# A change to a kernel

A Trainium2 kernel in raw Bass. Each change is traced through the code before it is run; then its result is given, and at the end why.

## The inputs

From the reference program:

~~~python
kernel_name = 'mk_prb_d1_jaxref_r8_1775c2'
~~~

The reference program's inputs, by name, type and shape:

~~~text
L0_attn_hidden_states: float32 [8, 256, 128]
L0_attn_Wq: float32 [128, 128]
L0_attn_Wf: float32 [128, 128]
L0_attn_Wi: float32 [128, 128]
L0_attn_g_weight: float32 [128]
L0_attn_Wo: float32 [128, 128]
L0_ffn_centroids: float32 [8, 128]
L0_ffn_Wp: float32 [128, 128]
L0_ffn_bp: float32 [128]
L0_ffn_W1: float32 [8, 128, 512]
L0_ffn_b1: float32 [8, 512]
L0_ffn_W2: float32 [8, 512, 128]
L0_ffn_b2: float32 [8, 128]
~~~

## The kernel

This version passes the check below. Parts that the changes do not touch are left out, as marked.

~~~python
from contextlib import ExitStack
import numpy as np
import concourse.bass as bass
from concourse import mybir
F32 = mybir.dt.float32
F32R = mybir.dt.float32r
I32 = mybir.dt.int32
U32 = mybir.dt.uint32
ALU = mybir.AluOpType
ACT = mybir.ActivationFunctionType
AX = mybir.AxisListType
P = 128
def gla_and_routed_experts(
    nc: bass.Bass,
    x_in: bass.AP,
    wq_in: bass.AP,
    wf_in: bass.AP,
    wi_in: bass.AP,
    gw_in: bass.AP,
    wo_in: bass.AP,
    cent_in: bass.AP,
    wp_in: bass.AP,
# ... lines 23 to 28 left out
):
    BATCH, T, D = x_in.shape
    H = 8
    DK = D // H
    E, _, F = w1_in.shape
    N = BATCH * T
    NB = N // P
    GB = 2
    G = BATCH // GB
    GT = GB * T
    BPG = GT // P
    TOPK = 2
    TILES = (N * TOPK + E * (P - 1)) // P
    FC = F // P
    RING = 4
    BANK = 512
    TP = T + 2
    LN_EPS = RMS_EPS = 1e-5
    MAX_NORM, BALL_EPS, NORM_CAP = 0.95, 1e-7, 0.99
    ARG_MIN = float(np.float32(1.0) + np.float32(BALL_EPS))
    FAR = 1e30
    RSQRT_GUESS = float(0x5F3759DF)
    NEWTON = 3
    RMS_STEPS = 3 + 3 * NEWTON
    QUERIES_AT = 3
    ROUTING_EACH = 2
    WARM = (24, 2, 2)
    RANK_AT = 10
    QSCALE = float(DK) ** -0.5
    assert D == P and GB == 2 and GT == BANK and F == BANK and TILES == 39 and DK * H == D
    ROWS_OUT = TOPK * N
    xs_dram = nc.dram_tensor("rows_by_expert", (TILES * P, D + 1), F32).ap()
    ys_dram = nc.dram_tensor("expert_rows_out", (ROWS_OUT, D), F32).ap()
    with ExitStack() as ctx:
        def sb(name, shape, dt=F32):
            return ctx.enter_context(nc.sbuf_tensor(name, shape, dt))
        def sem(name):
            return ctx.enter_context(nc.semaphore(name))
        pair = [ctx.enter_context(nc.psum_tensor(f"pair{i}", [P, GB, BANK], F32)) for i in range(2)]
        bank = [pair[i // 2][:, i % 2, :] for i in range(4)]
        bank += [ctx.enter_context(nc.psum_tensor(f"bank{i}", [P, BANK], F32)) for i in range(4, 8)]
        x_sb = sb("x_sb", [P, NB, D])
        xn = sb("xn", [P, NB, D + 1])
        xn_t = sb("xn_t", [P, G, GT])
        acc = x_sb
        stats = sb("stats", [P, NB, 6])
        mean_var = sb("mean_var", [P, NB, 2])
        var = sb("var", [P, NB])
# ... lines 77 to 93 left out
        before = sb("before", [P, P])
        head_ones = sb("head_ones", [P, D])
        spread = sb("spread", [P, DK, D], F32R)
        gather = sb("gather", [P, DK, D])
        no_rows = sb("no_rows", [P, D + 1])
        iota_e = sb("iota_e", [P, E])
        iota_e8 = sb("iota_e8", [P, E])
        tile_row = sb("tile_row", [1, TILES])
        not_first = sb("not_first", [P, E, NB])
        q_t = sb("q_t", [P, G, GT])
        gate = sb("gate", [P, BATCH, TP])
        v_t = sb("v_t", [P, BATCH, TP + 1])
        dv_f = sb("dv_f", [P, 2, GB, TP])
        dv_hi = sb("dv_hi", [P, BATCH, TP], F32R)
        dv_lo = sb("dv_lo", [P, BATCH, TP], F32R)
        sig_q = sb("sig_q", [P, 2, GT])
        state = sb("state", [P, 4, GB, TP])
        qstate = sb("qstate", [P, 2, GT])
        q_v = sb("q_v", [P, GT])
        o_t = sb("o_t", [P, GT])
# ... lines 114 to 136 left out
        cnt_i = sb("cnt_i", [P, 2, E], I32)
        pad_f = sb("pad_f", [P, 3, E])
        pos_f = sb("pos_f", [P, TOPK, NB])
        pos = sb("pos", [P, TOPK, NB], U32)
        own_f = sb("own_f", [1, TILES, E])
        own_s = sb("own_s", [1, 2, TILES])
        own = sb("own", [1, TILES + 1], I32)
        xs = [sb(f"xs{i}", [P, D + 1]) for i in range(RING)]
        place = [sb(f"place{i}", [P, 1], U32) for i in range(RING)]
# ... lines 146 to 161 left out
        s_dve = sem("s_dve")
# ... lines 163 to 170 left out
        s_rp = sem("s_rp")
        s_gate = sem("s_gate")
        s_v = sem("s_v")
        s_sigq = sem("s_sigq")
        s_q = sem("s_q")
        s_dvf = sem("s_dvf")
        s_dvh = sem("s_dvh")
        s_dvl = sem("s_dvl")
        s_gwo = sem("s_gwo")
        s_cp = sem("s_cp")
        s_cpt = sem("s_cpt")
        s_cpe = sem("s_cpe")
        s_route = sem("s_route")
        s_rank = sem("s_rank")
        s_pos = sem("s_pos")
        s_own = sem("s_own")
        s_sent = sem("s_sent")
        s_vb = sem("s_vb")
        s_again = sem("s_again")
        s_scan = sem("s_scan")
        s_qs = sem("s_qs")
        s_red = sem("s_red")
        s_qsum = sem("s_qsum")
        s_qv = sem("s_qv")
        s_ot = sem("s_ot")
        s_osq = sem("s_osq")
        s_ms = sem("s_ms")
        s_att = sem("s_att")
        s_rms = sem("s_rms")
        s_acc = sem("s_acc")
        s_xs = [sem(f"s_xs{i}") for i in range(RING)]
        s_place = sem("s_place")
        s_w1 = sem("s_w1")
        s_b1t = sem("s_b1t")
        s_b1 = sem("s_b1")
        s_b1in = sem("s_b1in")
        s_ids = sem("s_ids")
        s_tr = sem("s_tr")
        s_xst = sem("s_xst")
        s_l1 = sem("s_l1")
        s_hb = sem("s_hb")
        s_hg = sem("s_hg")
        s_l2 = sem("s_l2")
        s_yb = sem("s_yb")
        s_ys = [sem(f"s_ys{i}") for i in range(RING)]
        s_yg = [sem(f"s_yg{g}") for g in range(G)]
        s_ysc = sem("s_ysc")
        s_ysum = sem("s_ysum")
        s_fin = sem("s_fin")
        s_out = sem("s_out")
        x_rows = x_in.rearrange("b t d -> (b t) d").rearrange("(n p) d -> p n d", p=P)
        out_rows = out.rearrange("b t d -> (b t) d").rearrange("(n p) d -> p n d", p=P)
        LAG = 3
        ROUNDS = (TILES - LAG) // RING
        assert ROUNDS * RING + LAG == TILES
        serial = iter(range(1 << 20))
        block = ctx.enter_context(nc.Block())
        @block.sync
        def _(sp):
            for g in range(G):
                sp.dma_start(x_sb[:, g * BPG:(g + 1) * BPG, :], x_rows[:, g * BPG:(g + 1) * BPG, :]).then_inc(s_x[g], 16)
                if g == 0:
                    sp.dma_start(cent[:], cent_in).then_inc(s_cent, 16)
            sp.dma_start(b1_rows[:], b1_in.rearrange("e (c p) -> (e c) p", p=P)).then_inc(s_b1in, 16)
            sp.wait_ge(s_zero, 1)
            sp.dma_start(xs_dram.rearrange("(n p) d -> p n d", p=P),
                         no_rows[:].unsqueeze(1).to_broadcast([P, TILES, D + 1])).then_inc(s_zfill, 16)
            sp.dma_start(wo[:], wo_in).then_inc(s_wo, 16)
            sp.dma_start(gw[:], gw_in.rearrange("(p o) -> p o", o=1)).then_inc(s_wo, 16)
            sp.dma_start(w1[:], w1_in.rearrange("e d f -> d e f")).then_inc(s_wexp, 16)
            sp.dma_start(w2[:].rearrange("p e (c d) -> p e c d", c=FC),
                         w2_in.rearrange("e (c p) d -> p e c d", p=P)).then_inc(s_wexp, 16)
            sp.dma_start(b2[:].rearrange("p e f -> p (e f)"),
                         b2_in.rearrange("e f -> (e f)").partition_broadcast(P)).then_inc(s_wexp, 16)
            def load_rows(t, u):
                sp.dma_start(xs[u][:], xs_dram[bass.ds(t * P, P), :]).then_inc(s_xs[u], 16)
            sp.wait_ge(s_sent, 16 * TOPK * NB)
            for t in range(RING):
                load_rows(t, t)
            with sp.Fori(1, ROUNDS) as i:
                for u in range(RING):
# ... lines 252 to 254 left out
                    load_rows(t, u)
            for t in range(RING * ROUNDS, TILES):
                sp.wait_ge(s_tr, t - RING + 1)
                sp.wait_ge(s_place, t - RING + 1)
                load_rows(t, t % RING)
            for u in range(RING):
                sp.wait_ge(s_ys[u], 16 * len(range(u, TILES, RING)))
            ys_rows = ys_dram.rearrange("(k n p) d -> p k n d", k=TOPK, p=P)
            for g in range(G):
# ... lines 264 to 271 left out
            sp.wait_ge(s_out, 16 * G)
        @block.gpsimd
        def _(pool):
            step = [0]
            def link(ins):
                step[0] += 1
                ins.then_inc(s_const, 1)
                pool.wait_ge(s_const, step[0])
            nc.gpsimd.memset(ones[:], 1.0).then_inc(s_const, 1)
            step[0] += 1
            link(nc.gpsimd.memset(ident[:], 0.0))
            link(nc.gpsimd.affine_select(out=ident[:], in_=ident[:], compare_op=ALU.not_equal, fill=1.0,
                                         base=0, pattern=[[-1, P]], channel_multiplier=1))
            link(nc.gpsimd.memset(v_t[:, :, 0:1], 0.0))
            link(nc.gpsimd.memset(v_t[:, :, T + 1:TP + 1], 0.0))
            link(nc.gpsimd.memset(gate[:, :, 0:1], 0.0))
            link(nc.gpsimd.memset(gate[:, :, T + 1:TP], 0.0))
            link(nc.gpsimd.memset(no_rows[:, 0:D], 0.0))
            nc.gpsimd.memset(no_rows[:, D:D + 1].bitcast(I32), ROWS_OUT).then_inc(s_zero, 1)
            link(nc.gpsimd.affine_select(out=before[:], in_=ones[:], compare_op=ALU.is_gt, fill=0.0,
                                         base=0, pattern=[[1, P]], channel_multiplier=-1))
            link(nc.gpsimd.iota(iota_e[:], [[1, E]], base=0, channel_multiplier=0, allow_small_or_imprecise_dtypes=True))
            link(nc.gpsimd.iota(iota_e8[:], [[1, E]], base=E, channel_multiplier=0, allow_small_or_imprecise_dtypes=True))
            link(nc.gpsimd.iota(tile_row[:], [[P, TILES]], base=0, channel_multiplier=0, allow_small_or_imprecise_dtypes=True))
            link(nc.gpsimd.memset(not_first[:], 1.0))
            link(nc.gpsimd.memset(not_first[:, :, 0], 0.0))
            ho = head_ones[:].rearrange("p (h d) -> p h d", h=H)
            link(nc.gpsimd.affine_select(out=ho, in_=ones[:].rearrange("p (h d) -> p h d", h=H), compare_op=ALU.is_ge,
                                         fill=0.0, base=0, pattern=[[-DK, H], [0, DK]], channel_multiplier=1))
            link(nc.gpsimd.affine_select(out=ho, in_=ho, compare_op=ALU.is_ge,
                                         fill=0.0, base=DK - 1, pattern=[[DK, H], [0, DK]], channel_multiplier=-1))
            link(nc.gpsimd.affine_select(out=gather[:].rearrange("p j (h d) -> p j h d", h=H),
                                         in_=ho.unsqueeze(1).to_broadcast([P, DK, H, DK]),
                                         compare_op=ALU.is_equal, fill=0.0, base=0,
                                         pattern=[[1, DK], [0, H], [-1, DK]], channel_multiplier=0))
            link(nc.gpsimd.memset(spread_f, 0.0))
            link(nc.gpsimd.affine_select(out=spread[:].rearrange("p j (h d) -> p j h d", h=H),
                                         in_=spread_f.rearrange("p j (h d) -> p j h d", h=H),
                                         compare_op=ALU.not_equal, fill=1.0, base=0,
                                         pattern=[[-1, DK], [-DK, H], [0, DK]], channel_multiplier=1))
            for g in range(G):
                bs = slice(g * GB, (g + 1) * GB)
                pool.wait_ge(s_v, g + 1)
                nc.gpsimd.tensor_tensor(dv_f[:, g % 2], v_t[:, bs, 0:TP], v_t[:, bs, 1:TP + 1], ALU.subtract).then_inc(s_dvf, 1)
                pool.wait_ge(s_dvf, g + 1)
                pool.wait_ge(s_dvh, g + 1)
                nc.gpsimd.tensor_tensor(dv_lo[:, bs, :], dv_f[:, g % 2], dv_hi[:, bs, :].bitcast(F32), ALU.subtract).then_inc(s_dvl, 1)
            pool.wait_ge(s_xn, G)
            for k in range(TOPK):
                if k > 0:
                    pool.wait_ge(s_sent, 16 * k * NB)
                nc.gpsimd.iota(xn[:, :, D].bitcast(I32), [[P, NB]], base=k * N, channel_multiplier=1).then_inc(s_ids, 1)
                pool.wait_ge(s_ids, k + 1)
                if k == 0:
                    pool.wait_ge(s_pos, 1)
                    pool.wait_ge(s_zfill, 16)
                for n in range(NB):
                    nc.gpsimd.indirect_dma_start(
                        out=xs_dram, out_offset=bass.IndirectOffsetOnAxis(ap=pos[:, k, n:n + 1], axis=0),
                        in_=xn[:, n, :], in_offset=None).then_inc(s_sent, 16)
            last_row = pool.alloc_register("last_row")
            limit = pool.alloc_register("limit")
            pool.reg_mov(last_row, ROWS_OUT - 1)
            def return_rows(t, u):
                pool.wait_ge(s_yb, t + 1)
                pool.reg_add(limit, last_row, 0)
                nc.gpsimd.indirect_dma_start(
                    out=ys_dram, out_offset=bass.IndirectOffsetOnAxis(ap=place_y[u][:, 0:1], axis=0),
                    in_=yb[u][:], in_offset=None, bounds_check=pool.snap(limit, min_val=0, max_val=ROWS_OUT - 1), oob_is_err=False).then_inc(s_ys[u], 16)
            with pool.Fori(0, ROUNDS) as i:
                for u in range(RING):
                    return_rows(RING * i + u, u)
            for t in range(RING * ROUNDS, TILES):
                return_rows(t, t % RING)
            pool.wait_ge(s_acc, G - 1)
            for g in range(G):
                ns = slice(g * BPG, (g + 1) * BPG)
                pool.wait_ge(s_ysc, g + 1)
                nc.gpsimd.tensor_tensor(y_rows[:, 0, ns, :], y_rows[:, 0, ns, :], y_rows[:, 1, ns, :], ALU.add).then_inc(s_ysum, 1)
                pool.wait_ge(s_ysum, g + 1)
                nc.gpsimd.tensor_tensor(acc[:, ns, :], acc[:, ns, :], y_rows[:, 0, ns, :], ALU.add).then_inc(s_fin, 1)
        IDENT, EDGES, CONSTS = 3, 7, 19
        TURN_BANK = (0, 1, 2, 3)
        PP_BANK = (6, 4, 6, 4)
        I_F_Q_BANKS = ((3, 4, 5),) + ((6, 6, 6),) * (G - 1)
        @block.scalar
        def _(act):
# ... lines 359 to 363 left out
            def channel_major(g):
                act.wait_ge(s_xtp, g + 1)
                nc.scalar.copy(xn_t[:, g, :], bank[TURN_BANK[g]][:]).then_inc(s_xnt, 1)
            def routing_projection(g):
                act.wait_ge(s_wproj, 16 * 5)
                act.wait_ge(s_pp, g + 1)
                if g >= 2:
                    act.wait_ge(s_rp, g - 1)
                nc.scalar.activation(xp_t[:, g % 2], bank[PP_BANK[g]][:], ACT.Identity, bias=bp[:, 0:1])
                nc.scalar.activation(xp_sq[:, g % 2], bank[PP_BANK[g]][:], ACT.Square, bias=bp[:, 0:1]).then_inc(s_xp, 1)
            def attention_projections(g):
                bs = slice(g * GB, (g + 1) * GB)
                b_i, b_f, b_q = I_F_Q_BANKS[g]
                act.wait_ge(s_ip, g + 1)
                if g == 0:
                    act.wait_ge(s_const, EDGES)
                nc.scalar.copy(v_t[:, bs, 1:T + 1], bank[b_i][:].rearrange("p (b t) -> p b t", b=GB)).then_inc(s_v, 1)
                act.wait_ge(s_fp, g + 1)
                nc.scalar.activation(gate[:, bs, 1:T + 1], bank[b_f][:].rearrange("p (b t) -> p b t", b=GB),
                                     ACT.Sigmoid).then_inc(s_gate, 1)
                act.wait_ge(s_dvf, g + 1)
                nc.scalar.copy(dv_hi[:, bs, :], dv_f[:, g % 2]).then_inc(s_dvh, 1)
                act.wait_ge(s_qp, g + 1)
                if g >= 2:
                    act.wait_ge(s_q, g - 1)
                nc.scalar.activation(sig_q[:, g % 2], bank[b_q][:], ACT.Sigmoid).then_inc(s_sigq, 1)
            channel_major(0)
# ... lines 391 to 400 left out
            def attention(g):
                act.wait_ge(s_ot, g + 1)
                nc.scalar.activation(o_sq[:], o_t[:], ACT.Square).then_inc(s_osq, 1)
            def turn(s, u):
                act.wait_ge(s_tr, s + 1)
                nc.scalar.copy(xs_t[u % 2][:], bank[5 - u % 2][:, 0:P]).then_inc(s_xst, 1)
            def gelu(t, u):
                act.wait_ge(s_hb, t + 1)
                nc.scalar.activation(hg[u], hb[u % 2][:], ACT.Gelu).then_inc(s_hg, 1)
# ... lines 410 to 420 left out
            def steps(i):
                for u in range(RING):
                    s = RING * i + LAG + u
                    act.wait_ge(s_l1, s - 1)
                    turn(s, (LAG + u) % RING)
                    if not isinstance(s, int) or s > 4:
                        act.wait_ge(s_l2, s - 4)
                    gelu(s - 1, (LAG + u - 1) % RING)
            steps(0)
            with act.Fori(1, ROUNDS) as i:
                steps(i)
            act.wait_ge(s_l2, TILES - 4)
            gelu(TILES - 1, (TILES - 1) % RING)
            for g in range(G):
                act.wait_ge(s_yg[g], 16 * TOPK)
# ... lines 436 to 441 left out
        def _(pe):
            def keep_busy(b, n):
                for _ in range(n):
                    nc.tensor.matmul(bank[b][:, BANK - P:BANK], ones[:], ones[:], start=True, stop=True)
# ... lines 446 to 448 left out
            def turn_group(g):
                pe.wait_ge(s_xn, g + 1)
                for j in range(BPG):
                    last = nc.tensor.transpose(bank[TURN_BANK[g]][:, j * P:(j + 1) * P], xn[:, g * BPG + j, 0:D], ident[:])
                last.then_inc(s_xtp, 1)
            def distances(g):
                pe.wait_ge(s_xp, g + 1)
                for j in range(BPG):
                    c = (g * BPG + j) * 2 * E
                    nc.tensor.matmul(bank[7][:, c:c + E], xp_t[:, g % 2, j * P:(j + 1) * P], cp_t[:], start=True, stop=True)
                    last = nc.tensor.matmul(bank[7][:, c + E:c + E + 1], xp_sq[:, g % 2, j * P:(j + 1) * P],
                                            ones[:, 0:1], start=True, stop=True)
                last.then_inc(s_rp, 1)
# ... lines 462 to 472 left out
            def routing_product(g):
                pe.wait_ge(s_xnt, g + 1)
                nc.tensor.matmul(bank[PP_BANK[g]][:], wp[:], xn_t[:, g, :], start=True, stop=True).then_inc(s_pp, 1)
# ... lines 476 to 489 left out
            def projections():
                for g in range(1, G):
                    for w, b, done, used, n in zip((wi, wf, wq), I_F_Q_BANKS[g], (s_ip, s_fp, s_qp), (s_q, s_v, s_gate), (g, g + 1, g + 1)):
                        pe.wait_ge(used, n)
                        nc.tensor.matmul(bank[b][:], w[:], xn_t[:, g, :], start=True, stop=True).then_inc(done, 1)
                        yield
            def ranks():
                pe.wait_ge(s_route, 1)
                pe.wait_ge(s_qv, 1)
                chosen = r_big[9][:].rearrange("p n e -> p (n e)")
                nc.tensor.matmul(bank[5][:, 0:NB * E], before[:], chosen, start=True, stop=True)
                nc.tensor.matmul(bank[5][:, NB * E:2 * NB * E], ones[:], chosen, start=True, stop=True).then_inc(s_rank, 1)
            def spread_v(g, j, done=s_vb):
                for b in range(GB):
                    rows = [d[:, bass.ds(g * GB + b, 1), :].rearrange("p o t -> p (o t)") for d in (dv_hi, dv_lo)]
                    ps = bank[2 * (j % 2) + b][:, BANK - TP:BANK] if b == 0 else bank[2 * (j % 2) + b][:, 0:TP]
                    nc.tensor.matmul(ps, spread[:, j, :], rows[0], start=True, stop=False)
                    last = nc.tensor.matmul(ps, spread[:, j, :], rows[1], start=False, stop=True)
                last.then_inc(done, 1)
            def project():
                for j in range(BPG):
                    last = nc.tensor.matmul(bank[6][:, j:j + 1], o_sq[:, j * P:(j + 1) * P], ones[:, 0:1], start=True, stop=True)
                last.then_inc(s_ms, 1)
                for j in range(BPG):
                    last = nc.tensor.matmul(bank[7][:, j * D:(j + 1) * D], o_t[:, j * P:(j + 1) * P], gwo[:],
                                            start=True, stop=True)
                last.then_inc(s_att, 1)
            later = projections()
            def attention(g, first, last):
                if first:
                    pe.wait_ge(s_q, 1)
                nc.tensor.matmul(bank[5][:], head_ones[:], q_t[:, bass.ds(g, 1), :].rearrange("p o t -> p (o t)"),
                                 start=True, stop=True).then_inc(s_qsum, 1)
                for j in range(DK):
                    if j + 3 < DK or not last:
                        if first and j + 3 == DK:
                            pe.wait_ge(s_dvl, G)
                        pe.wait_ge(s_scan, g * DK + j + 2)
                        if j + 3 < DK:
                            spread_v(g, j + 3)
                        else:
                            spread_v(g + 1, j + 3 - DK)
                    pe.wait_ge(s_qs, g * DK + j + 1)
                    if j == 0 and not first:
                        pe.wait_ge(s_ot, g)
                    nc.tensor.matmul(bank[4][:], gather[:, j, :], qstate[:, j % 2], start=(j == 0),
                                     stop=(j == DK - 1)).then_inc(s_red, 1)
                    if j == 1 and not first and not last:
                        pe.wait_ge(s_osq, g)
                        project()
                    if first:
                        next(later, None)
                    if j == RANK_AT and first:
                        ranks()
            pe.wait_ge(s_const, CONSTS)
            pe.wait_ge(s_dvl, 1)
            spread_v(0, 0)
            distances(2)
            pe.wait_ge(s_xnt, G)
            spread_v(0, 1)
            distances(3)
            pe.wait_ge(s_scan, 1)
            spread_v(0, 2)
            attention(0, True, False)
            pe.wait_ge(s_pos, 1)
            pe.wait_ge(s_q, G)
            pe.wait_ge(s_gwo, 1)
            with pe.Fori(1, G - 1) as g:
                attention(g, False, False)
            def turn(s, u):
                nc.tensor.transpose(bank[5 - u % 2][:, 0:P], xs[u][:, 0:D], ident[:]).then_inc(s_tr, 1)
            def layer1(t, u):
                pe.wait_ge(s_xst, t + 1)
                pe.wait_ge(s_w1, t + 1)
                for c in range(FC):
                    last = nc.tensor.matmul(bank[2 + u % 2][:, c * P:(c + 1) * P], w1_now[u % 2][:, c * P:(c + 1) * P],
                                            xs_t[u % 2][:], start=True, stop=True)
                last.then_inc(s_l1, 1)
            def layer2(t, u, e):
                pe.wait_ge(s_hg, t + 1)
                for c in range(FC):
                    last = nc.tensor.matmul(bank[u % 2][:, 0:D], hg[u][:, c * P:(c + 1) * P],
                                            w2[:, bass.ds(e, 1), c * D:(c + 1) * D].rearrange("p o f -> p (o f)"),
                                            start=(c == 0), stop=(c == FC - 1))
                last.then_inc(s_l2, 1)
            def experts(t, n):
                regs = [pe.alloc_register(f"expert_{k}_{next(serial)}") for k in range(n)]
                pe.load(regs, own[0:1, bass.ds(t, n)])
                return [pe.snap(r, min_val=0, max_val=E - 1) for r in regs]
            pe.wait_ge(s_wexp, 48)
            pe.wait_ge(s_own, 1)
# ... lines 581 to 592 left out
            def steps(i):
                ex = experts(RING * i, RING)
                for u in range(RING):
# ... lines 596 to 601 left out
                    layer1(s - 1, b)
                    if not isinstance(s, int) or s > 4:
                        pe.wait_ge(s_yb, s - 4)
                    layer2(s - 3, c, ex[u])
            steps(0)
            with pe.Fori(1, ROUNDS) as i:
                steps(i)
            ex = experts(TILES - 3, 3)
            pe.wait_ge(s_hb, TILES - 2)
            layer1(TILES - 1, (TILES - 1) % RING)
            for t in range(TILES - 3, TILES):
                pe.wait_ge(s_yb, t - 1)
                layer2(t, t % RING, ex[t - TILES + 3])
            pe.wait_ge(s_yb, TILES)
            pe.wait_ge(s_acc, G - 1)
            spread_v(G - 1, 1, s_again)
# ... lines 618 to 622 left out
        def _(dve):
            chain = [0]
            def link(ins):
                chain[0] += 1
                ins.then_inc(s_dve, 1)
                dve.wait_ge(s_dve, chain[0])
            V = nc.vector
            def rsqrt(y, x, t):
                yield V.tensor_scalar(t.bitcast(I32), x.bitcast(I32), 1, None, ALU.logical_shift_right)
                yield V.tensor_scalar(y.bitcast(I32), t.bitcast(I32), -1.0, RSQRT_GUESS, ALU.mult, ALU.add)
                for _ in range(NEWTON):
                    yield V.tensor_tensor(t, y, y, ALU.mult)
                    yield V.scalar_tensor_tensor(out=t, in0=t, scalar=-0.5, in1=x, op0=ALU.mult, op1=ALU.mult)
                    yield V.scalar_tensor_tensor(out=y, in0=t, scalar=1.5, in1=y, op0=ALU.add, op1=ALU.mult)
            def layernorm(first, last, between):
                for g in range(first, last):
                    dve.wait_ge(s_x[g], 16)
                    for n in range(g * BPG, (g + 1) * BPG):
                        ins = V.bn_stats(stats[:, n, :], x_sb[:, n, :])
                        if first > 0 and n < last * BPG - 1:
                            next(between, None)
                ns = slice(first * BPG, last * BPG)
                link(ins)
                for n in range(first * BPG, last * BPG):
                    ins = V.bn_aggr(mean_var[:, n, :], stats[:, n, :])
                link(ins)
                link(V.tensor_scalar(var[:, ns], mean_var[:, ns, 1], LN_EPS, None, ALU.add))
                for ins in rsqrt(rstd[:, ns], var[:, ns], halves[:, ns]):
                    n = settled(ins)
                    next(between, None)
                    dve.wait_ge(s_dve, n)
                for g in range(first, last):
                    for n in range(g * BPG, (g + 1) * BPG):
                        ins = V.tensor_scalar(xn[:, n, 0:D], x_sb[:, n, :], mean_var[:, n, 0:1], rstd[:, n:n + 1],
                                              ALU.subtract, ALU.mult)
                    ins.then_inc(s_xn, 1)
            def settled(ins):
                chain[0] += 1
                ins.then_inc(s_dve, 1)
                return chain[0]
            def centroids():
                dve.wait_ge(s_cent, 16)
                n = settled(V.tensor_tensor(cent_sq[:], cent[:], cent[:], ALU.mult))
                yield
                dve.wait_ge(s_dve, n)
                n = settled(V.tensor_reduce(cent_s[:, 0:1], cent_sq[:], AX.X, ALU.add))
                yield
                dve.wait_ge(s_dve, n)
                for ins in rsqrt(cent_s[:, 2:3], cent_s[:, 0:1], cent_s[:, 1:2]):
                    n = settled(ins)
                    yield
                    dve.wait_ge(s_dve, n)
                n = settled(V.tensor_scalar(cent_s[:, 3:4], cent_s[:, 2:3], MAX_NORM, 1.0, ALU.mult, ALU.min))
                yield
                dve.wait_ge(s_dve, n)
                V.tensor_scalar(cent_p[:], cent[:], cent_s[:, 3:4], None, ALU.mult).then_inc(s_cp, 1)
                yield
                yield
# ... lines 681 to 690 left out
                dve.wait_ge(s_b1t, 1)
                n = settled(V.tensor_scalar(c_n2[:], bank[7][:, E:2 * E], NORM_CAP, None, ALU.min))
                yield
                dve.wait_ge(s_dve, n)
# ... lines 695 to 697 left out
            def queries(g):
                dve.wait_ge(s_sigq, g + 1)
                V.scalar_tensor_tensor(out=q_t[:, g, :], in0=bank[I_F_Q_BANKS[g][2]][:], scalar=QSCALE, in1=sig_q[:, g % 2],
                                       op0=ALU.mult, op1=ALU.mult).then_inc(s_q, 1)
            fill = centroids()
            layernorm(0, 1, fill)
# ... lines 704 to 707 left out
            def tok(i):
                return r_tok[i][:].unsqueeze(2).to_broadcast([P, NB, E])
            def exp(a):
                return a[:].unsqueeze(1).to_broadcast([P, NB, E])
            def routing():
                dve.wait_ge(s_rp, G)
# ... lines 714 to 720 left out
                for ins in rsqrt(r_tok[1][:], r_tok[0][:], r_tok[2][:]):
                    n = settled(ins)
                    yield
                    dve.wait_ge(s_dve, n)
                n = settled(V.tensor_scalar(r_tok[2][:], r_tok[1][:], MAX_NORM, 1.0, ALU.mult, ALU.min))
                yield
                dve.wait_ge(s_dve, n)
# ... lines 728 to 733 left out
                dve.wait_ge(s_dve, n)
                n = settled(V.tensor_scalar(r_tok[5][:], r_tok[4][:], NORM_CAP, None, ALU.min))
                yield
                dve.wait_ge(s_dve, n)
# ... lines 738 to 746 left out
                dve.wait_ge(s_dve, n)
                n = settled(V.tensor_scalar(r_big[4][:], r_big[3][:], BALL_EPS, None, ALU.add))
                yield
                dve.wait_ge(s_dve, n)
# ... lines 751 to 762 left out
                for k in range(TOPK):
                    n = settled(V.tensor_reduce(m12[:, k, :], arg[:], AX.X, ALU.min))
                    yield
                    dve.wait_ge(s_dve, n)
                    n = settled(V.tensor_tensor(r_big[2][:], arg[:], m12[:, k, :].unsqueeze(2).to_broadcast([P, NB, E]), ALU.is_equal))
                    yield
                    dve.wait_ge(s_dve, n)
                    n = settled(V.scalar_tensor_tensor(out=r_big[3][:], in0=r_big[2][:], scalar=-float(E), in1=exp(iota_e8),
                                                op0=ALU.mult, op1=ALU.add))
                    yield
                    dve.wait_ge(s_dve, n)
                    n = settled(V.tensor_reduce(r_tok[7][:], r_big[3][:], AX.X, ALU.min))
                    yield
                    dve.wait_ge(s_dve, n)
# ... lines 777 to 796 left out
            def weights():
                n = settled(V.tensor_scalar(u_a[:], m12[:], 1.0, None, ALU.subtract))
                yield
                dve.wait_ge(s_dve, n)
# ... lines 801 to 818 left out
                dve.wait_ge(s_dve, n)
                n = settled(V.tensor_scalar(r_tok[1][:], r_tok[0][:], 1.0, None, ALU.add))
                yield
                dve.wait_ge(s_dve, n)
# ... lines 823 to 828 left out
            def places(hot):
# ... lines 830 to 839 left out
                V.tensor_tensor(exc[:], inc[:], tot[:], ALU.subtract)
                n = settled(V.tensor_scalar(cnt_i[:, 0, :], inc[:, :, NB - 1], float(P - 1), None, ALU.add))
                yield
                dve.wait_ge(s_dve, n)
                SH = P.bit_length() - 1
                n = settled(V.tensor_scalar(cnt_i[:, 1, :], cnt_i[:, 0, :], SH, SH, ALU.logical_shift_right, ALU.logical_shift_left))
                yield
                dve.wait_ge(s_dve, n)
                n = settled(V.tensor_copy(pad_f[:, 0, :], cnt_i[:, 1, :]))
                yield
                dve.wait_ge(s_dve, n)
                n = settled(V.tensor_tensor_scan(pad_f[:, 1, :], ones[:, 0:E], pad_f[:, 0, :], 0.0, ALU.mult, ALU.add))
                yield
                dve.wait_ge(s_dve, n)
                n = settled(V.tensor_tensor(pad_f[:, 2, :], pad_f[:, 1, :], pad_f[:, 0, :], ALU.subtract))
                yield
                dve.wait_ge(s_dve, n)
                n = settled(V.tensor_tensor(tot[:], exc[:], pad_f[:, 2, :].unsqueeze(2).to_broadcast([P, E, NB]), ALU.add))
                yield
                dve.wait_ge(s_dve, n)
                n = settled(V.tensor_tensor(inc[:], rank, tot[:], ALU.add))
                yield
                dve.wait_ge(s_dve, n)
                for k in range(TOPK):
                    n = settled(V.tensor_tensor(r_big[2][:], hot[k][:], inc[:].rearrange("p e n -> p n e"), ALU.mult))
                    yield
                    dve.wait_ge(s_dve, n)
                    n = settled(V.tensor_reduce(pos_f[:, k, :], r_big[2][:], AX.X, ALU.add))
                    yield
                    dve.wait_ge(s_dve, n)
                V.tensor_copy(pos[:], pos_f[:]).then_inc(s_pos, 1)
                n = settled(V.tensor_tensor(own_f[:], pad_f[0:1, 1, :].unsqueeze(1).to_broadcast([1, TILES, E]),
                                     tile_row[:].unsqueeze(2).to_broadcast([1, TILES, E]), ALU.is_le))
                yield
                dve.wait_ge(s_dve, n)
                n = settled(V.tensor_reduce(own_s[:, 0, :], own_f[:], AX.X, ALU.add))
                yield
                dve.wait_ge(s_dve, n)
                n = settled(V.tensor_scalar(own_s[:, 1, :], own_s[:, 0, :], float(E - 1), None, ALU.min))
                yield
                dve.wait_ge(s_dve, n)
                V.tensor_copy(own[:, 0:TILES], own_s[:, 1, :]).then_inc(s_own, 1)
            def scans(g, j):
                n = g * DK + j
                dve.wait_ge(s_vb, n + 1)
                if not isinstance(n, int) or n >= 4:
                    dve.wait_ge(s_qs, n - 3)
                V.tensor_tensor_scan(state[:, j % 4].rearrange("p b t -> p (b t)"),
                                     gate[:, bass.ds(g * GB, GB), :].rearrange("p b t -> p (b t)"),
                                     pair[j % 2][:].rearrange("p b t -> p (b t)")[:, BANK - TP:BANK + TP], 0.0, ALU.mult, ALU.add).then_inc(s_scan, 1)
            def times_q(g, j):
                n = g * DK + j
                dve.wait_ge(s_scan, n + 1)
                if not isinstance(n, int) or n >= 2:
                    dve.wait_ge(s_red, n - 1)
                V.tensor_tensor(qstate[:, j % 2].rearrange("p (b t) -> p b t", b=GB), state[:, j % 4, :, 1:T + 1],
                                q_t[:, bass.ds(g, 1), :].rearrange("p o (b t) -> p (o b) t", b=GB),
                                ALU.mult).then_inc(s_qs, 1)
            def finish(g):
                done = RMS_STEPS * g
                dve.wait_ge(s_ms, g + 1)
                V.tensor_scalar(rms[:, 0, :], bank[6][:, 0:BPG], 1.0 / D, RMS_EPS, ALU.mult, ALU.add).then_inc(s_rms, 1)
                yield
                dve.wait_ge(s_rms, done + 1)
                for k, ins in enumerate(rsqrt(rms[:, 1, :], rms[:, 0, :], rms[:, 2, :])):
                    ins.then_inc(s_rms, 1)
                    yield
                    dve.wait_ge(s_rms, done + k + 2)
                dve.wait_ge(s_att, g + 1)
                for j in range(BPG):
                    n = bass.ds(g * BPG + j, 1)
                    ins = V.scalar_tensor_tensor(out=acc[:, n, :].rearrange("p o d -> p (o d)"), in0=bank[7][:, j * D:(j + 1) * D],
                                                 scalar=rms[:, 1, j:j + 1], in1=x_sb[:, n, :].rearrange("p o d -> p (o d)"),
                                                 op0=ALU.mult, op1=ALU.add)
                ins.then_inc(s_acc, 1)
            def add_up(g):
                dve.wait_ge(s_red, (g + 1) * DK)
                dve.wait_ge(s_qv, g + 1)
                V.tensor_tensor(o_t[:], bank[4][:], q_v[:], ALU.add).then_inc(s_ot, 1)
            def attention(g, first, last, between, start, each):
                for j in range(DK):
                    if j + 1 < DK:
                        scans(g, j + 1)
                    elif not last:
                        if first:
                            dve.wait_ge(s_gate, G)
                        scans(g + 1, 0)
                    if j == 0 and not first and not last:
                        add_up(g - 1)
                    if j >= start:
                        for _ in range(each):
                            next(between, None)
                    times_q(g, j)
                    if first and j % 3 == 0 and QUERIES_AT <= j < QUERIES_AT + 3 * (G - 1):
                        queries((j - QUERIES_AT) // 3 + 1)
                    if j >= start:
                        for _ in range(each):
                            next(between, None)
                    if j == 1:
                        if not first:
                            dve.wait_ge(s_ot, g)
                        dve.wait_ge(s_qsum, g + 1)
                        V.tensor_tensor(q_v[:].rearrange("p (b t) -> p b t", b=GB), bank[5][:].rearrange("p (b t) -> p b t", b=GB),
                                        v_t[:, bass.ds(g * GB, GB), 2:T + 2], ALU.mult).then_inc(s_qv, 1)
                for _ in between:
                    pass
            dve.wait_ge(s_gate, 1)
            scans(0, 0)
            attention(0, True, False, routing(), 0, ROUTING_EACH)
            with dve.Fori(1, G - 1) as g:
                attention(g, False, False, finish(g - 1), 2, 1)
            def take_weights(t, u, e):
                V.tensor_copy(w1_now[u % 2][:], w1[:, bass.ds(e, 1), :].rearrange("p o f -> p (o f)")).then_inc(s_w1, 1)
            def take_places(t, u):
                V.tensor_copy(place[u][:], xs[u][:, D:D + 1].bitcast(U32)).then_inc(s_place, 1)
            def bias1(t, u, e):
                dve.wait_ge(s_l1, t + 1)
                V.tensor_tensor(hb[u % 2][:].rearrange("p (c t) -> p c t", c=FC), bank[2 + u % 2][:].rearrange("p (c t) -> p c t", c=FC),
                                b1[:, bass.ds(e, 1), :].rearrange("p o c -> p (o c)").unsqueeze(2).to_broadcast([P, FC, P]),
                                ALU.add).then_inc(s_hb, 1)
            def bias2(t, u, e):
                dve.wait_ge(s_place, t + 1)
                V.tensor_copy(place_y[u][:], place[u][:])
                dve.wait_ge(s_l2, t + 1)
                V.tensor_tensor(yb[u][:], bank[u % 2][:, 0:D], b2[:, bass.ds(e, 1), :].rearrange("p o f -> p (o f)"), ALU.add).then_inc(s_yb, 1)
            def experts(t, n):
                regs = [dve.alloc_register(f"expert_{k}_{next(serial)}") for k in range(n)]
                dve.load(regs, own[0:1, bass.ds(t, n)])
                return [dve.snap(r, min_val=0, max_val=E - 1) for r in regs]
            dve.wait_ge(s_wexp, 48)
            dve.wait_ge(s_own, 1)
            ex = experts(0, 3)
            take_weights(0, 0, ex[0])
            take_weights(1, 1, ex[1])
            for t in range(3):
                dve.wait_ge(s_xs[t], 16)
                take_places(t, t)
            add_up(G - 2)
            bias1(0, 0, ex[0])
            take_weights(2, 2, ex[2])
            bias1(1, 1, ex[1])
            last_finish = finish(G - 2)
            def between(i):
                if isinstance(i, int):
                    next(last_finish, None)
            def steps(i):
                ex = experts(RING * i, RING + LAG)
                for u in range(RING):
                    s = RING * i + LAG + u
                    a, b, c = (LAG + u) % RING, (LAG + u - 1) % RING, u
                    dve.wait_ge(s_l1, s - 1)
                    between(i)
                    take_weights(s, a, ex[u + LAG])
                    between(i)
                    dve.wait_ge(s_hg, s - 2)
                    bias1(s - 1, b, ex[u + LAG - 1])
                    dve.wait_ge(s_xs[a], 16 * (i + (LAG + u) // RING + 1))
                    if not isinstance(s, int) or s > 3:
                        dve.wait_ge(s_yb, s - 3)
                    between(i)
                    take_places(s, a)
                    if not isinstance(i, int):
                        dve.wait_ge(s_ys[c], 16 * i)
                    bias2(s - 3, c, ex[u])
                    between(i)
            steps(0)
            with dve.Fori(1, ROUNDS) as i:
                steps(i)
            ex = experts(TILES - 3, 3)
            dve.wait_ge(s_hg, TILES - 2)
            bias1(TILES - 1, (TILES - 1) % RING, ex[2])
            for t in range(TILES - 3, TILES):
                dve.wait_ge(s_ys[t % RING], 16 * (t // RING))
                bias2(t, t % RING, ex[t - TILES + 3])
            dve.wait_ge(s_again, 2)
            attention(G - 1, False, True, iter(()), DK, 0)
            add_up(G - 1)
            dve.wait_ge(s_fin, G)
            for _ in finish(G - 1):
                pass
_INS = ["L0_attn_hidden_states", "L0_attn_Wq", "L0_attn_Wf", "L0_attn_Wi", "L0_attn_g_weight", "L0_attn_Wo",
        "L0_ffn_centroids", "L0_ffn_Wp", "L0_ffn_bp", "L0_ffn_W1", "L0_ffn_b1", "L0_ffn_W2", "L0_ffn_b2"]
def kernel(**inputs):
# ... lines 1023 to 1028 left out
    for name in _INS:
        a = _np.ascontiguousarray(inputs[name])
        arrays[f"in_{name}_dram"] = a
        args.append(nc.dram_tensor(f"in_{name}_dram", a.shape, _mybir.dt.from_np(a.dtype), kind="ExternalInput").ap())
    shape = inputs["L0_attn_hidden_states"].shape
    args.append(nc.dram_tensor("out_0_dram", shape, _mybir.dt.float32, kind="ExternalOutput").ap())
    gla_and_routed_experts(nc, *args)
    r = _run(nc, [arrays], core_ids=[0])
    return r.results[0]["out_0_dram"]
~~~

## The check

Each version is built for the chip and then run in the instruction-level simulator with its race detector on. The run must end, and the outputs must be finite and agree with the reference within bounds. A version can fail by a data race, a semaphore race, a deadlock, NaN or inf, wrong values, a read of memory that it has not written, or a refusal by the build. The simulator fills memory that was never written with NaN and refuses most reads of bytes that still belong to an earlier tile. The race detector takes semaphore waits and drains, with what follows from them, as order. Queue order serves between TensorE's matmuls and transposes, except in the row-tile case below; on another engine it does not order a compute instruction's write after an earlier compute instruction's read, whatever the distance. It also counts as data races, when nothing orders them, two engines on one PSUM bank and 32-partition quadrant, reads included; two matmuls from different row tiles of one tiling mode into one bank and quadrant; and two Pool instructions in which different Q7 cores both read or both write the same 16 partitions, the cores being counted from each operand's start partition. A wait on an engine's compute instruction covers its earlier compute instructions. Most reads of SBUF or PSUM bytes last written under another tensor's name are refused, padding included.

## Change 1, to the kernel above

~~~diff
--- before.py
+++ after.py
@@ -52,6 +52,8 @@
     RMS_STEPS = 3 + 3 * NEWTON
     QUERIES_AT = 3
     ROUTING_EACH = 2
+    ON_POOL = (3, 5, 7, 9, 11, 13)
+    DIFFERENCES_AT = (0, 3, 6)
     WARM = (24, 2, 2)
     RANK_AT = 10
     QSCALE = float(DK) ** -0.5
@@ -189,6 +191,7 @@
         s_again = sem("s_again")
         s_scan = sem("s_scan")
         s_qs = sem("s_qs")
+        s_qs_pool = sem("s_qs_pool")
         s_red = sem("s_red")
         s_qsum = sem("s_qsum")
         s_qv = sem("s_qv")
@@ -223,6 +226,12 @@
         LAG = 3
         ROUNDS = (TILES - LAG) // RING
         assert ROUNDS * RING + LAG == TILES
+        def multiplied(n):
+            if isinstance(n, int) and n < DK:
+                if n in ON_POOL:
+                    return s_qs_pool, ON_POOL.index(n) + 1
+                return s_qs, n + 1 - len([m for m in ON_POOL if m < n])
+            return s_qs, n + 1 - len(ON_POOL)
         serial = iter(range(1 << 20))
         block = ctx.enter_context(nc.Block())
         @block.sync
@@ -309,13 +318,23 @@
                                          in_=spread_f.rearrange("p j (h d) -> p j h d", h=H),
                                          compare_op=ALU.not_equal, fill=1.0, base=0,
                                          pattern=[[-1, DK], [-DK, H], [0, DK]], channel_multiplier=1))
-            for g in range(G):
+            def differences(g):
                 bs = slice(g * GB, (g + 1) * GB)
                 pool.wait_ge(s_v, g + 1)
                 nc.gpsimd.tensor_tensor(dv_f[:, g % 2], v_t[:, bs, 0:TP], v_t[:, bs, 1:TP + 1], ALU.subtract).then_inc(s_dvf, 1)
                 pool.wait_ge(s_dvf, g + 1)
                 pool.wait_ge(s_dvh, g + 1)
                 nc.gpsimd.tensor_tensor(dv_lo[:, bs, :], dv_f[:, g % 2], dv_hi[:, bs, :].bitcast(F32), ALU.subtract).then_inc(s_dvl, 1)
+            differences(0)
+            for j in range(DK):
+                if j in ON_POOL:
+                    pool.wait_ge(s_q, 1)
+                    pool.wait_ge(s_scan, j + 1)
+                    pool.wait_ge(s_red, j - 1)
+                    nc.gpsimd.tensor_tensor(qstate[:, j % 2].rearrange("p (b t) -> p b t", b=GB), state[:, j % 4, :, 1:T + 1],
+                                            q_t[:, 0, :].rearrange("p (b t) -> p b t", b=GB), ALU.mult).then_inc(s_qs_pool, 1)
+                if j in DIFFERENCES_AT:
+                    differences(DIFFERENCES_AT.index(j) + 1)
             pool.wait_ge(s_xn, G)
             for k in range(TOPK):
                 if k > 0:
@@ -529,7 +548,7 @@
                             spread_v(g, j + 3)
                         else:
                             spread_v(g + 1, j + 3 - DK)
-                    pe.wait_ge(s_qs, g * DK + j + 1)
+                    pe.wait_ge(*multiplied(g * DK + j))
                     if j == 0 and not first:
                         pe.wait_ge(s_ot, g)
                     nc.tensor.matmul(bank[4][:], gather[:, j, :], qstate[:, j % 2], start=(j == 0),
@@ -868,22 +887,17 @@
                     yield
                     dve.wait_ge(s_dve, n)
                 V.tensor_copy(pos[:], pos_f[:]).then_inc(s_pos, 1)
-                n = settled(V.tensor_tensor(own_f[:], pad_f[0:1, 1, :].unsqueeze(1).to_broadcast([1, TILES, E]),
+            def owners():
+                link(V.tensor_tensor(own_f[:], pad_f[0:1, 1, :].unsqueeze(1).to_broadcast([1, TILES, E]),
                                      tile_row[:].unsqueeze(2).to_broadcast([1, TILES, E]), ALU.is_le))
-                yield
-                dve.wait_ge(s_dve, n)
-                n = settled(V.tensor_reduce(own_s[:, 0, :], own_f[:], AX.X, ALU.add))
-                yield
-                dve.wait_ge(s_dve, n)
-                n = settled(V.tensor_scalar(own_s[:, 1, :], own_s[:, 0, :], float(E - 1), None, ALU.min))
-                yield
-                dve.wait_ge(s_dve, n)
+                link(V.tensor_reduce(own_s[:, 0, :], own_f[:], AX.X, ALU.add))
+                link(V.tensor_scalar(own_s[:, 1, :], own_s[:, 0, :], float(E - 1), None, ALU.min))
                 V.tensor_copy(own[:, 0:TILES], own_s[:, 1, :]).then_inc(s_own, 1)
             def scans(g, j):
                 n = g * DK + j
                 dve.wait_ge(s_vb, n + 1)
                 if not isinstance(n, int) or n >= 4:
-                    dve.wait_ge(s_qs, n - 3)
+                    dve.wait_ge(*multiplied(n - 4))
                 V.tensor_tensor_scan(state[:, j % 4].rearrange("p b t -> p (b t)"),
                                      gate[:, bass.ds(g * GB, GB), :].rearrange("p b t -> p (b t)"),
                                      pair[j % 2][:].rearrange("p b t -> p (b t)")[:, BANK - TP:BANK + TP], 0.0, ALU.mult, ALU.add).then_inc(s_scan, 1)
@@ -929,7 +943,8 @@
                     if j >= start:
                         for _ in range(each):
                             next(between, None)
-                    times_q(g, j)
+                    if not first or j not in ON_POOL:
+                        times_q(g, j)
                     if first and j % 3 == 0 and QUERIES_AT <= j < QUERIES_AT + 3 * (G - 1):
                         queries((j - QUERIES_AT) // 3 + 1)
                     if j >= start:
@@ -946,6 +961,7 @@
             dve.wait_ge(s_gate, 1)
             scans(0, 0)
             attention(0, True, False, routing(), 0, ROUTING_EACH)
+            dve.wait_ge(*multiplied(ON_POOL[-1]))
             with dve.Fori(1, G - 1) as g:
                 attention(g, False, False, finish(g - 1), 2, 1)
             def take_weights(t, u, e):
@@ -966,15 +982,16 @@
                 regs = [dve.alloc_register(f"expert_{k}_{next(serial)}") for k in range(n)]
                 dve.load(regs, own[0:1, bass.ds(t, n)])
                 return [dve.snap(r, min_val=0, max_val=E - 1) for r in regs]
+            owners()
             dve.wait_ge(s_wexp, 48)
             dve.wait_ge(s_own, 1)
             ex = experts(0, 3)
             take_weights(0, 0, ex[0])
+            add_up(G - 2)
             take_weights(1, 1, ex[1])
             for t in range(3):
                 dve.wait_ge(s_xs[t], 16)
                 take_places(t, t)
-            add_up(G - 2)
             bias1(0, 0, ex[0])
             take_weights(2, 2, ex[2])
             bias1(1, 1, ex[1])
~~~

### Trace

1. The hunks in order.
 - Constants `ON_POOL = (3, 5, 7, 9, 11, 13)` and `DIFFERENCES_AT = (0, 3, 6)`, and a new semaphore `s_qs_pool`.
 - Helper `multiplied(n)`, mapping a product index to a semaphore and value.
 - Pool: the loop over `differences(g)` is split up and interleaved with products for j in `ON_POOL`; it touches `qstate`, `state`, `q_t`, `v_t`, `dv_f`, `dv_hi`, `dv_lo`, `s_q`, `s_scan`, `s_red`, `s_qs_pool`, `s_v`, `s_dvf`, `s_dvh`, `s_dvl`.
 - PE: the wait before the `gather` matmul uses `multiplied`.
 - DVE: the `own` chain leaves `places` and becomes `owners()`; the wait in `scans` uses `multiplied`; `times_q` is skipped for Pool's j in group 0; one wait is added before the loop; `owners()` is called before the experts; `add_up(G - 2)` moves earlier.

2. Sizes. DK = 128/8 = 16 and GT = 512, so T = 256. With TILES = 39 and E = 8, N = 2048 fits ((4096 + 1016)/128 floors to 39). Hence NB = 16 and G = 4, which the four entries of `TURN_BANK` confirm.

3. Does `multiplied` count correctly? DVE products 0, 1, 2 give `s_qs` 1, 2, 3; product 4 gives 5 − 1 = 4; 6 gives 5; 8 gives 6; 12 gives 8; 14 gives 15 − 6 = 9; 15 gives 10. Product 16 gives 17 − 6 = 11, which continues the sequence. Pool products 3, 5, 7, 9, 11, 13 give `s_qs_pool` 1 to 6. Each semaphore has one incrementing engine. The counts agree.

4. Does the runtime loop lose the Pool wait for product 13? In the loop, `scans(1, 1)` has n = 17 as an expression and waits `s_qs` >= 13 + 1 − 6 = 8, which names product 12. The added `dve.wait_ge(*multiplied(ON_POOL[-1]))` before the loop waits `s_qs_pool` >= 6, so `state[:, 1]` is free. Closed by that line.

5. Are Pool's accesses to `qstate` ordered? Product 3 writes slot 1 after `pool.wait_ge(s_red, j - 1)`, that is `s_red` >= 2: matmul 1 is complete, and it followed DVE's product 1. DVE's product 15 waits `s_red` >= 14, so matmul 13 has read Pool's last product. `state` is read after `s_scan` >= j + 1, and `q_t[:, 0, :]` after `s_q` >= 1. The operands are all in SBUF, which Pool may use. No race is found here.

6. Is `dv_f` still ordered? `differences(2)` rewrites slot 0, which `dv_lo` of group 0 read earlier on Pool. Between them Pool waits `s_dvf` >= 2, on a compute instruction behind that read, and a wait on a compute instruction covers the engine's earlier compute instructions. ACT's read was awaited through `s_dvh` >= 1. Closed.

7. Now the progress of Pool against PE. Pool's program is `differences(0)`, `differences(1)` (j = 0), product 3, `differences(2)` (j = 3), product 5, `differences(3)` (j = 6), product 7, and so on. Each `differences(g)` holds Pool at `pool.wait_ge(s_dvh, g + 1)`. On ACT, `attention_projections(g)` increments `s_dvh` only after `act.wait_ge(s_fp, g + 1)` and the sigmoid. The calls for later groups are in omitted lines, but the function's body is printed whole.

8. Where does PE issue those projections? `projections()` yields after each matmul in the order ip, fp, qp for g = 1, 2, 3, and `next(later, None)` stands after the `gather` matmul of each j. `later` is created just before `attention`, and the lines from there to `attention(0, True, False)` are printed with no other `next`. So:
 - j = 0: ip 1; j = 1: fp 1; j = 2: qp 1;
 - j = 3: ip 2; j = 4: fp 2; j = 5: qp 2;
 - j = 6: ip 3; j = 7: fp 3; j = 8: qp 3.

9. First trip: `differences(1)` needs fp 1, at j = 1 behind matmul 1. Products 0 and 1 are DVE's, so Pool is released. Product 3 then waits `s_scan` >= 4 and `s_red` >= 2, both available, and sets `s_qs_pool` to 1. PE's matmul 3 proceeds and issues ip 2 once `queries(1)` gives `s_q` = 2; that query needs qp 1, issued at j = 2.

10. Middle trip: `differences(2)` needs `s_dvh` >= 3, hence fp 2, issued at j = 4 behind matmul 4. That matmul waits `s_qs` >= 4, DVE's product 4. DVE reaches it after `queries(1)`. No Pool product stands in front, so Pool goes on to product 5 and `s_qs_pool` becomes 2. PE passes matmul 5 and issues qp 2, ACT makes `sig_q` of group 2, and `queries(2)` sets `s_q` to 3.

11. Last trip: PE passes matmul 6 on `s_qs` >= 5 and issues ip 3 on `s_q` >= 3. ACT copies `v_t`, making `s_v` = 4. Pool's `differences(3)` writes `dv_f` (`s_dvf` = 4) and stops at `pool.wait_ge(s_dvh, 4)`. ACT is at `act.wait_ge(s_fp, 4)`, because the sigmoid comes before the `dv_hi` copy. `s_fp` reaches 4 only through fp 3, which PE issues at j = 7 after matmul 7.

12. Can matmul 7 go? Its wait is `pe.wait_ge(*multiplied(7))`, and `ON_POOL.index(7) + 1` = 3, so it needs `s_qs_pool` >= 3. The third increment is Pool's product 7, which Pool's in-order program places after `differences(3)`. The count stands at 2. Cycle: Pool waits for ACT, ACT for fp 3, fp 3 for PE's wait, and that wait for Pool. Before the change Pool held no product, so matmul 7 depended on DVE alone.

13. Could another engine break it? Only ACT's printed copy raises `s_dvh`, and the group 3 projection comes only from `projections()`. DVE can make scan 8 and product 8's preparations but does not make product 7, since `if not first or j not in ON_POOL` skips it. Nothing does.

14. Remaining places. `owners()` reads `pad_f` and writes `own` with `link` between its steps, and `s_own` follows; nothing read earlier needs `own`, though `places` is partly left out. `add_up(G - 2)` keeps its own waits on `s_red` and `s_qv`. Neither is reached.

15. The cycle of steps 11 and 12 depends on no timing and comes in group 0, before the moved tail code. No earlier race was found in steps 3 to 6. The forecast is that the run stops with Pool, ACT and PE waiting on one another around j = 7.

Verdict before the run: it deadlocks (chance of passing: 3 in 100).

### Result

The version deadlocked.

~~~text
DeadlockException: Deadlock detected!
simulate(): machine quiescent with 46 timeline(s) still parked — deadlock:
  core 0 I-2020: parked on SemWait { wait: SyncWait { sync_type: semaphore, id: 123, ant_name: Some("s_sigq"), wait_mode: sem_ge_imm, wait_value: Some(4), wait_reg: None }, receive_overhead_ns: 7 }
  core 0 I-228: parked on SemWait { wait: SyncWait { sync_type: semaphore, id: 126, ant_name: Some("s_dvh"), wait_mode: sem_ge_imm, wait_value: Some(4), wait_reg: None }, receive_overhead_ns: 35 }
  core 0 I-483: parked on SemWait { wait: SyncWait { sync_type: semaphore, id: 116, ant_name: Some("s_fp"), wait_mode: sem_ge_imm, wait_value: Some(4), wait_reg: None }, receive_overhead_ns: 8 }
  core 0 I-66: parked on SemWait { wait: SyncWait { sync_type: semaphore, id: 136, ant_name: Some("s_sent"), wait_mode: sem_ge_imm, wait_value: Some(512), wait_reg: None }, receive_overhead_ns: 0 }
  core 0 I-822: parked on SemWait { wait: SyncWait { sync_type: semaphore, id: 141, ant_name: Some("s_qs_pool"), wait_mode: sem_ge_imm, wait_value: Some(3), wait_reg: None }, receive_overhead_ns: 29 }
[cut]
~~~

## Trying a fix

Steps 11 and 12 found it: the printed waits are Pool's `s_dvh` >= 4, ACT's `s_fp` >= 4, PE's `s_qs_pool` >= 3 and, downstream, DVE's `s_sigq` >= 4 and SP's `s_sent` >= 512. The message is cut. The last entry of `DIFFERENCES_AT` must place `differences(3)` behind product 7.

~~~diff
--- before.py
+++ after.py
@@ -54,5 +54,5 @@
     ROUTING_EACH = 2
     ON_POOL = (3, 5, 7, 9, 11, 13)
-    DIFFERENCES_AT = (0, 3, 6)
+    DIFFERENCES_AT = (0, 3, 7)
     WARM = (24, 2, 2)
     RANK_AT = 10
~~~

With 7, Pool makes product 7 first, so `s_qs_pool` reaches 3, matmul 7 goes and fp 3 follows; ACT can then raise `s_dvh` to 4 and Pool goes on to product 9. PE needs `s_dvl` >= 4 only at j = 13. Groups 1 and 2 stay free of the cycle. The counts do not change. The remaining risk is the moved `owners()` and `add_up`, which the deadlock hid and which border on left-out lines. Chance of passing: 88 in 100.

The patched version passed the check.

The run confirms that the cycle is gone and that the hidden `owners()` and `add_up(G - 2)` moves pass together; no run tested either alone, and the patched version was not run on a chip. The patch cures the fault. It gives up only the start of `differences(3)` ahead of product 7. The entries 0 and 3 need no mending: no Pool product up to j = 1 or j = 4 stands behind their waits.

## Why change 1 failed

The deciding rule comes from the code: each engine takes its waits in program order, and these waits form a cycle that no timing can open. In the first kernel the same waits on Pool were harmless, since DVE made every product.

A chip would hang too: the Trainium skill's page on debugging hangs lists unsatisfiable semaphore waits as a cause.

The trace in hindsight. Steps 11 and 12 decided it, and both hold.

Step 13 stops short in "DVE can make scan 8 and product 8's preparations". Matmul 6 makes `s_red` 7, so DVE completes product 8 itself. Its scans 9 and 10 also pass, since PE issues `spread_v(0, 10)` before the blocked matmul, and DVE then parks in `queries(3)`. The conclusion that no other engine breaks the cycle holds.

Step 14 rested partly on the left-out lines of `places`. The first run stopped before that code; the patched version keeps it and passed.

To carry over. When work that another engine waits for moves onto an in-order queue that already blocks on that engine's later output, directly or through a third engine as ACT is here, list for each blocking wait which product must precede it. Here that is one number per trip, the j whose matmul releases the projection: every Pool product up to that j must be issued before the wait.
